# A change to a kernel

A Trainium2 kernel in Tile for eight cores. Each change is traced through the code before it is run; then its result is given, and at the end why.

## The inputs

From the reference program:

~~~python
kernel_name = 'mk_macaron_d1_jaxref_r8_68ff08'
_drawn_inputs = setup_float32
def setup_float32(seed: int=0):
    np.random.seed(seed)
    _w = jnp.asarray
    def _L0_attn_setup():
        import jax, jax.numpy as jnp
        import numpy as np
        D_MODEL = 128
        N_HEADS = 16
        D_K = D_MODEL // N_HEADS
        THETA = 10000.0
        def _rope(x, pos):
            half = D_K // 2
            inv_freq = THETA ** (-jnp.arange(0, half, dtype=jnp.float32) * 2.0 / D_K)
            ang = pos[:, None].astype(jnp.float32) * inv_freq[None, :]
            cos, sin = (jnp.cos(ang), jnp.sin(ang))
            x1, x2 = (x[..., 0::2], x[..., 1::2])
            r1 = x1 * cos - x2 * sin
            r2 = x1 * sin + x2 * cos
            out = jnp.stack([r1, r2], axis=-1).reshape(x.shape)
            return out
        key = jax.random.key(0)
        ks = jax.random.split(key, 5)
        b, s = (4, 256)
        sc = 1.0 / np.sqrt(D_MODEL)
        return {'x': jax.random.normal(ks[0], (b, s, D_MODEL), dtype=jnp.float32), 'Wq': jax.random.normal(ks[1], (D_MODEL, D_MODEL), dtype=jnp.float32) * sc, 'Wk': jax.random.normal(ks[2], (D_MODEL, D_MODEL), dtype=jnp.float32) * sc, 'Wv': jax.random.normal(ks[3], (D_MODEL, D_MODEL), dtype=jnp.float32) * sc, 'Wo': jax.random.normal(ks[4], (D_MODEL, D_MODEL), dtype=jnp.float32) * sc}
    _L0_attn_in = _L0_attn_setup()
    def _L0_ffn_setup():
        import jax, jax.numpy as jnp
        import numpy as np
        B, S, D, F, E = (4, 256, 128, 512, 8)
        LN_EPS = 1e-05
        key = jax.random.key(0)
        ks = jax.random.split(key, 6)
        sc = 0.02
        return {'x': jax.random.normal(ks[0], (B, S, D), dtype=jnp.float32), 'Wr': jax.random.normal(ks[1], (D, E), dtype=jnp.float32) * sc, 'br': jnp.zeros((E,), jnp.float32), 'ln_g': jnp.ones((D,), jnp.float32), 'ln_b': jnp.zeros((D,), jnp.float32), 'W1': jax.random.normal(ks[2], (E, D, F), dtype=jnp.float32) * sc, 'b1': jnp.zeros((E, F), jnp.float32), 'W2': jax.random.normal(ks[3], (E, F, D), dtype=jnp.float32) * sc, 'b2': jnp.zeros((E, D), jnp.float32)}
    _L0_ffn_in = _L0_ffn_setup()
    _d = {'L0_attn_x': _L0_attn_in['x'], 'L0_attn_Wq': _L0_attn_in['Wq'], 'L0_attn_Wk': _L0_attn_in['Wk'], 'L0_attn_Wv': _L0_attn_in['Wv'], 'L0_attn_Wo': _L0_attn_in['Wo'], 'L0_ffn_Wr': _L0_ffn_in['Wr'], 'L0_ffn_br': _L0_ffn_in['br'], 'L0_ffn_ln_g': _L0_ffn_in['ln_g'], 'L0_ffn_ln_b': _L0_ffn_in['ln_b'], 'L0_ffn_W1': _L0_ffn_in['W1'], 'L0_ffn_b1': _L0_ffn_in['b1'], 'L0_ffn_W2': _L0_ffn_in['W2'], 'L0_ffn_b2': _L0_ffn_in['b2']}
    _x0 = _d['L0_attn_x']
    _d['L0_attn_x'] = jax.random.normal(jax.random.fold_in(jax.random.key(0), 1), (4, 1024, 128), dtype=_x0.dtype)
    del _x0
    return _d
def setup_float32(seed=0):
    import zlib
    import numpy as np
    out = dict(_drawn_inputs(seed))
    spreads = {'L0_ffn_br': (0.0, 0.381),
     'L0_ffn_ln_g': (1.0, 0.6),
     'L0_ffn_ln_b': (0.0, 0.8),
     'L0_ffn_b1': (0.0, 0.8),
     'L0_ffn_b2': (0.0, 0.452)}
    factors = {'L0_ffn_Wr': 2.753, 'L0_ffn_W1': 4.869, 'L0_ffn_W2': 3.81}
    for name, (base, spread) in spreads.items():
        noise = np.random.default_rng([zlib.crc32(name.encode()), seed]).standard_normal(out[name].shape)
        drawn = base * np.exp(spread * noise) if base else spread * noise
        out[name] = jnp.asarray(drawn.astype(out[name].dtype))
    for name, factor in factors.items():
        out[name] = (out[name] * factor).astype(out[name].dtype)
    return out
def setup_inputs():
    return {k: jnp.asarray(v).astype(jnp.bfloat16) for k, v in setup_float32(0).items()}
~~~

## The kernel

This version passes the check below. Parts that the changes do not touch are left out, as marked.

~~~python
import numpy as np
import ml_dtypes
import concourse.bass as bass
import concourse.tile as tile
from concourse import mybir
from concourse.replica_groups import get_cc_xor_peer_info
BF = mybir.dt.bfloat16
F32 = mybir.dt.float32
I32 = mybir.dt.int32
A = mybir.AluOpType
F = mybir.ActivationFunctionType
X = mybir.AxisListType.X
ET = mybir.EngineType
POOL = ET.Pool
EPS = 1e-5
E = 8
NEG = -1.0e30
SCALE = 1.0 / float(np.sqrt(8.0))
SAFE = 75.0
def input_shard_spec():
    return {"L0_attn_x": (("core_a", "core_b"), None, None)}
def _tables():
    ident = np.eye(128, dtype=np.float32)
    p = np.arange(128)
    desc = np.tile(8.0 - np.arange(8, dtype=np.float32)[None, :], (128, 1))
# ... lines 26 to 46 left out
def _peer(arm, r_to):
    me = arm.logical
    tgt = me - me % 8 + r_to
    return get_cc_xor_peer_info(me, me ^ tgt, node_id_4=arm.node_id_4)
INF = float("inf")
def _merge(streams, fill, t0=0.0):
    t = t0
    live = []
    for g in streams:
        live.append([g, next(g)])
    while live:
        best, bready = None, INF
        for ent in live:
            r = ent[1][0]
            r = r() if callable(r) else r
            if r <= t:
                best = ent
                break
            if r < bready:
                bready, best = r, ent
        else:
            assert bready < INF, "all streams blocked"
            fill(bready - t)
            t = bready
        cost = best[1][1]
        start = t
        t = t + cost
        try:
            best[1] = best[0].send(start)
        except StopIteration:
            live.remove(best)
    return t
def kernel(tc, ins, outs):
# ... lines 80 to 87 left out
    PS = bass.MemoryType.PSUM
    with (
        tc.tile_pool(name="const", bufs=1) as cp,
        tc.tile_pool(name="work", bufs=2) as wp,
        tc.tile_pool(name="pp", bufs=12) as ppool,
        tc.tile_pool(name="psS", bufs=2, space=PS) as psS,
        tc.tile_pool(name="psO", bufs=1, space=PS) as psO,
        tc.tile_pool(name="psM", bufs=3, space=PS) as psM,
    ):
# ... lines 97 to 99 left out
        xall = cp.tile([128, 4, 128], BF, name="xall")
        warm = cp.tile([128, 1], F32, name="warm")
# ... lines 102 to 104 left out
        cb = cp.tile([128, 768], BF, name="cb")
        nc.scalar.dma_start(out=cb[:, 0:128], in_=cb_d[:, 0:128])
        wr_b = cp.tile([128, 8], BF, name="wr_b")
        nc.scalar.dma_start(out=wr_b[:], in_=ins["L0_ffn_Wr"][:, :])
        cf = cp.tile([128, 280], F32, name="cf")
        nc.scalar.dma_start(out=cf[:], in_=cf_d[:, :])
        warm2 = cp.tile([128, 1], F32, name="warm2")
        nc.scalar.activation(warm2[:], warm[:], F.Exp)
        sel = cp.tile([128, 1024], BF, name="sel")
        nc.gpsimd.memset(sel[:], 0.0)
        gb_b = cp.tile([128, 2], BF, name="gb_b")
        nc.gpsimd.dma_start(out=gb_b[:, 0:1], in_=ins["L0_ffn_ln_g"][:].rearrange("(p o) -> p o", o=1))
        nc.gpsimd.dma_start(out=gb_b[:, 1:2], in_=ins["L0_ffn_ln_b"][:].rearrange("(p o) -> p o", o=1))
        br_b = cp.tile([128, 8], BF, name="br_b")
        nc.gpsimd.dma_start(out=br_b[:], in_=ins["L0_ffn_br"][:].partition_broadcast(128))
        nc.gpsimd.dma_start(out=sel[0:8, :], in_=sel_d[:, :])
        b1r = cp.tile([128, 512], BF, name="b1r")
        nc.gpsimd.memset(b1r[:], 0.0)
        b2r = cp.tile([8, 128], BF, name="b2r")
        dum = cp.tile([128, 512], BF, name="dum")
# ... lines 125 to 128 left out
        for q in range(4):
            a = cp.tile([128, 2, 512], BF, name=f"w1_{q}")
            nc.sync.dma_start(out=a[:], in_=ins["L0_ffn_W1"][2 * q : 2 * q + 2, :, :].rearrange("e d f -> d e f"))
            w1.append(a)
        w2t = [cp.tile([128, 4, 4, 128], BF, name=f"w2_{q}") for q in range(2)]
        wqkvo = cp.tile([128, 4, 128], BF, name="wqkvo")
# ... lines 135 to 140 left out
        ct = cp.tile([128, 1088], BF, name="ct")
# ... lines 142 to 151 left out
        nhalf = cp.tile([128, 8], F32, name="nhalf")
        nc.vector.memset(nhalf[:], -0.5)
        eighth = cp.tile([128, 1], F32, name="eighth")
        nc.vector.memset(eighth[:], 0.125)
        one4 = cp.tile([128, 1], F32, name="one4")
        nc.vector.memset(one4[:], 1.0)
        powd = cp.tile([128, 1], F32, name="powd")
        nc.gpsimd.tensor_tensor(out=powd[:], in0=one4[:], in1=nhalf[:, 0:1], op=A.pow)
        ln2 = cp.tile([128, 1], F32, name="ln2")
        nc.vector.memset(ln2[:], float(np.log(2.0)))
        QK = [cp.tile([128, 3, 128], BF, name=f"QK{t}") for t in range(4)]
        V = [cp.tile([128, 2, 16, 9], BF, name=f"V{t}") for t in range(4)]
        G = [cp.tile([128, 8, 128], BF, name=f"G{t}") for t in range(4)]
        x1 = [cp.tile([128, 128], F32, name=f"x1_{t}") for t in range(4)]
        x2 = [cp.tile([128, 128], F32, name=f"x2_{t}") for t in range(4)]
# ... lines 167 to 169 left out
        wr = cp.tile([128, 8], F32, name="wr")
        nc.scalar.copy(wr[:], wr_b[:])
        gb = cp.tile([128, 2], F32, name="gb")
        nc.scalar.copy(gb[:], gb_b[:])
        br = cp.tile([128, 8], F32, name="br")
        nc.scalar.copy(br[:], br_b[:])
        def dummy(n):
            dp = psO.tile([128, 512], F32, name="dp", tag="o")
            for _ in range(n):
                nc.tensor.matmul(dp[:], lhsT=dum[:, 0:128], rhs=dum[:], start=True, stop=True)
        def bankM():
            return psM.tile([128, 512], F32, name="bm", tag="m")
        def router(lps, sc, nt):
            small = lambda nm: wp.tile([128, nt, 8], F32, name=nm, tag=f"{nm}{nt}")
# ... lines 184 to 188 left out
            m2 = wp.tile([128, nt], F32, name="m2", tag=f"m2{nt}")
            mx = wp.tile([128, nt], F32, name="mx", tag=f"mx{nt}")
            ssum = wp.tile([128, nt], F32, name="ssum", tag=f"ssum{nt}")
            rs = wp.tile([128, nt], F32, name="rs", tag=f"rs{nt}")
            oh = wp.tile([128, nt, 8], BF, name="oh", tag=f"oh{nt}")
            ghb = wp.tile([128, nt, 8], BF, name="ghb", tag=f"ghb{nt}")
# ... lines 195 to 201 left out
            else:
                L = small("L")
# ... lines 204 to 211 left out
            def gate():
                nc.gpsimd.tensor_tensor(out=ex[:], in0=L2[:], in1=bc(mx[:]), op=A.subtract)
                nc.scalar.activation(ex2[:], ex[:], F.Exp, bias=ln2[:])
                nc.vector.reduce_sum(out=ssum[:], in_=ex2[:], axis=X)
                nc.vector.reciprocal(out=rs[:], in_=ssum[:])
                nc.vector.tensor_tensor(out=ohg[:], in0=oh[:], in1=bc(rs[:]), op=A.mult)
                nc.gpsimd.tensor_tensor(out=ghb[:], in0=oh[:], in1=bc(rs[:]), op=A.mult)
                return ohg
            def gate_t(gT):
                gp = psM.tile([8, 512], BF, name="gtp", tag="m")
                for i in range(nt):
                    nc.tensor.transpose(gp[:, i * 128 : i * 128 + 128], ghb[:, i, :], identb)
                nc.vector.tensor_copy(out=gT, in_=gp[:, 0 : nt * 128])
            return oh, gate, gate_t
        ev = {}
        def at_ev(*names):
            return lambda: max(ev.get(n, INF) for n in names)
        def layers(nt, ohT, gT, xm_of, ohg_of, finish, hpool, act, pre=None, gate_t=None):
            N = nt * 128
            per = 512 // N
            if hpool is psS:
                hb = psS.tile([128, 4, N], F32, name="hps", tag="S")
                hv = [hb[:, c, :] for c in range(4)]
            else:
                bks = [bankM() for _ in range(4 // per)]
                hv = [bks[c // per][:, (c % per) * N : (c % per) * N + N] for c in range(4)]
            u = N * 0.0005
            yield (0.0, 4 * u)
            for c in range(4):
                nc.tensor.matmul(hv[c], lhsT=b1r[:, c::4], rhs=ohT, start=(c % per == 0), stop=False, skip_group_check=True)
            for e in range(8):
                if pre is not None:
                    yield from pre(e)
                if e == 6 and gate_t is not None:
                    yield (0.0, 0.1 * nt)
                    gate_t()
                t = yield (0.0, 4 * u)
                for c in range(4):
                    nc.tensor.matmul(hv[c], lhsT=w1[e // 2][:, e % 2, c::4], rhs=xm_of(e), start=False, stop=(e == 7), skip_group_check=True)
            hs = wp.tile([128, 4, N], BF, name="hs", tag=f"hs{nt}")
            for k in range(4 // per):
                src = hv[k * per].rearrange("p n -> p n") if per == 1 else None
                if hpool is psS:
                    src = hb[:, k * per : k * per + per, :]
                else:
                    src = bks[k][:].rearrange("p (c n) -> p c n", c=per)
                if act and k % 2 == 0:
                    nc.scalar.activation(hs[:, k * per : k * per + per, :], src, F.Relu)
                else:
                    nc.vector.tensor_scalar(out=hs[:, k * per : k * per + per, :], in0=src, scalar1=0.0, scalar2=None, op0=A.max)
            rdy = t + 4 * u + (1.0 if act or nt == 1 else 1.6)
            for i in range(nt):
                sl = slice(i * 128, i * 128 + 128)
                ysel = wp.tile([128, 8, 128], BF, name="ysel")
                for hf in range(2):
                    yp = None
                    for c in range(4):
                        t = yield (rdy, 0.26)
                        if c == 0:
                            yp = bankM()
                        nc.tensor.matmul(yp[:], lhsT=hs[:, c, sl], rhs=w2t[hf][:, :, c, :], start=(c == 0), stop=(c == 3))
                    nc.vector.tensor_tensor(
                        out=ysel[:, 4 * hf : 4 * hf + 4, :], in0=yp[:].rearrange("p (e d) -> p e d", e=4),
                        in1=ohg_of(i)[:, 4 * hf : 4 * hf + 4].unsqueeze(2).to_broadcast([128, 4, 128]), op=A.mult,
                    )
                t = yield (t + 1.2, 0.6)
                yb = bankM()[:, 0:128]
                nc.tensor.matmul(yb, lhsT=gT[:, sl], rhs=b2r[:], start=True, stop=False)
                for e in range(8):
                    nc.tensor.matmul(yb, lhsT=identb, rhs=ysel[:, e, :], start=False, stop=(e == 7))
                finish(i, yb, t + 0.6)
        xm1 = cp.tile([128, 8, 512], BF, name="xm1")
        ohT1 = cp.tile([128, 512], BF, name="ohT1")
        nc.vector.memset(ohT1[:], 0.0)
        ohT2 = cp.tile([128, 2, 256], BF, name="ohT2")
        nc.gpsimd.memset(ohT2[:], 0.0)
        gT1 = cp.tile([8, 512], BF, name="gT1")
        def front():
            dummy(9)
            wps = bankM()
            nc.tensor.matmul(wps[:, 0:8], lhsT=cmat, rhs=wr[:], start=True, stop=True)
            wrc = cp.tile([128, 2, 8], BF, name="wrc")
            nc.scalar.copy(wrc[:, 0, :], wps[:, 0:8])
            xtp = psS.tile([128, 4, 128], BF, name="xtp", tag="S")
            for i in range(4):
                nc.tensor.transpose(xtp[:, i, :], xall[:, i, :], identb)
            xT = cp.tile([128, 512], BF, name="xT")
            nc.scalar.copy(xT[:], xtp[:].rearrange("p a b -> p (a b)"))
            mv = wp.tile([128, 4, 2], F32, name="mv4")
            ab = wp.tile([128, 2, 4], F32, name="ab4")
            rr = wp.tile([128, 2, 4], F32, name="rr4")
            sts = wp.tile([128, 4, 6], F32, name="st4")
# ... lines 304 to 307 left out
            nc.vector.tensor_scalar(out=ab[:, 0, :], in0=mv[:, :, 1], scalar1=EPS, scalar2=None, op0=A.add)
            nc.gpsimd.tensor_tensor(out=rr[:, 0, :], in0=ab[:, 0, :], in1=nhalf[:, 0:4], op=A.pow)
            nc.vector.tensor_scalar(out=ab[:, 1, :], in0=mv[:, :, 1], scalar1=1.0 + EPS, scalar2=EPS * EPS, op0=A.mult, op1=A.add)
            nc.gpsimd.tensor_tensor(out=rr[:, 1, :], in0=ab[:, 1, :], in1=nhalf[:, 0:4], op=A.pow)
            nc.vector.tensor_tensor(out=wrc[:, 1, :], in0=wps[:, 0:8], in1=wrc[:, 0, :], op=A.subtract)
            dummy(3)
# ... lines 314 to 317 left out
            dummy(10)
            oh, gate, gate_t = router(lps, rr[:, 0, :], 4)
            nb = wp.tile([128, 4], F32, name="nb4")
            nc.gpsimd.tensor_tensor(out=nb[:], in0=mv[:, :, 0], in1=rr[:, 1, :], op=A.mult)
            nbn = wp.tile([128, 4], F32, name="nbn4")
            nc.gpsimd.tensor_scalar(out=nbn[:], in0=nb[:], scalar1=-1.0, scalar2=None, op0=A.mult)
            zc = cp.tile([128, 4, 128], BF, name="zc")
            for i in range(2):
# ... lines 326 to 330 left out
            otp = psM.tile([8, 4, 128], BF, name="otp", tag="m")
# ... lines 332 to 334 left out
            xnT = cp.tile([128, 512], BF, name="xnT4")
            ztp = psS.tile([128, 4, 128], BF, name="ztp", tag="S")
# ... lines 337 to 341 left out
            mk = cp.tile([128, 4, 512], BF, name="mk4")
            def masks(e):
                if e == 0:
                    for k in range(3):
                        yield from mask1(k)
                elif e + 2 < 8:
                    yield from mask1(e + 2)
            def mask1(e):
                yield (0.0, 0.3)
                mp = bankM()
                nc.tensor.matmul(mp[:], lhsT=sel[:, e * 128 : e * 128 + 128], rhs=ohT1[:], start=True, stop=True)
                if e % 2 == 0:
                    nc.vector.tensor_tensor(out=xm1[:, e, :], in0=mp[:], in1=xnT[:], op=A.mult)
                else:
                    nc.scalar.copy(mk[:, e // 2, :], mp[:])
                    nc.vector.tensor_tensor(out=xm1[:, e, :], in0=mk[:, e // 2, :], in1=xnT[:], op=A.mult)
            return gate, masks, lambda: gate_t(gT1[:])
        wT = cp.tile([128, 5, 128], BF, name="wT")
        woT = [cp.tile([64, 2, 128], BF, name=f"woT{h}") for h in range(2)]
        def prep_w():
            t = yield (1.0, 0.4)
            pw = psM.tile([128, 4, 128], BF, name="pw", tag="m")
            for i in range(3):
                nc.tensor.transpose(pw[:, i, :], wqkvo[:, i, :], identb)
            for i, dst in ((0, 0), (1, 1), (2, 4)):
                nc.scalar.copy(wT[:, dst, :], pw[:, i, :])
            for i in range(2):
                sv = pw[:, i, :].rearrange("p (i two) -> p i two", two=2)
                dv = wT[:, 2 + i, :].rearrange("p (i two) -> p i two", two=2)
                nc.scalar.mul(dv[:, :, 0], sv[:, :, 1], -1.0)
                nc.scalar.copy(dv[:, :, 1], sv[:, :, 0])
            wop = cp.tile([128, 2, 64], BF, name="wop")
            wov = wqkvo[:, 3, :].rearrange("p (j two d) -> p two j d", two=2, d=8)
            for par in range(2):
                nc.scalar.copy(wop[:, par, :].rearrange("p (j d) -> p j d", d=8), wov[:, par])
            t = yield (t + 1.8, 0.2)
            pw2 = psM.tile([64, 2, 128], BF, name="pw2", tag="m")
            for par in range(2):
                nc.tensor.transpose(pw2[:, par, :], wop[:, par, :], identb)
            nc.scalar.copy(woT[0][:], pw2[:])
            nc.scalar.copy(woT[1][:], pw2[:])
            ev["w"] = t + 1.0
        def qkv(t):
            now = yield (at_ev(("x1", t), "w"), 0.0)
            st = wp.tile([128, 6], F32, name="st")
            nc.vector.bn_stats(out=st[:], in_=x1[t][:])
            mv = wp.tile([128, 2], F32, name="mvq")
            nc.vector.bn_aggr(out=mv[:], in_=st[:])
            ab = wp.tile([128, 1], F32, name="ab2")
            nc.vector.tensor_scalar(out=ab[:], in0=mv[:, 1:2], scalar1=EPS, scalar2=None, op0=A.add)
            rr = wp.tile([128, 1], F32, name="rr2")
            nc.gpsimd.tensor_tensor(out=rr[:], in0=ab[:], in1=nhalf[:, 0:1], op=A.pow)
            xa = wp.tile([128, 128], BF, name="xa")
            nc.vector.tensor_scalar(out=xa[:], in0=x1[t][:], scalar1=mv[:, 0:1], scalar2=rr[:, 0:1], op0=A.subtract, op1=A.mult)
            now = yield (now + 1.5, 0.1)
            xps = psM.tile([128, 128], BF, name="xps", tag="m")
            nc.tensor.transpose(xps[:], xa[:], identb)
            xaT = wp.tile([128, 128], BF, name="xaT")
            nc.scalar.copy(xaT[:], xps[:])
            now = yield (now + 0.6, 0.45)
            qk = psM.tile([128, 4, 128], F32, name="qk", tag="m")
            for i in range(4):
                nc.tensor.matmul(qk[:, i, :], lhsT=wT[:, i, :], rhs=xaT[:], start=True, stop=True)
            vp = psM.tile([64, 2, 128], F32, name="vp", tag="m")
            for hb in range(2):
                nc.tensor.matmul(vp[:, hb, :], lhsT=xaT[:, 64 * hb : 64 * hb + 64], rhs=wT[:, 4, :], start=True, stop=True)
            t1 = wp.tile([128, 2, 128], F32, name="t1")
            t2 = wp.tile([128, 2, 128], F32, name="t2")
            cos = ct[:, t * 128 : t * 128 + 128].unsqueeze(1).to_broadcast([128, 2, 128])
            sin = ct[:, 512 + t * 128 : 640 + t * 128].unsqueeze(1).to_broadcast([128, 2, 128])
            nc.vector.tensor_tensor(out=t1[:], in0=qk[:, 0:2, :], in1=cos, op=A.mult)
            nc.vector.tensor_tensor(out=t2[:], in0=qk[:, 2:4, :], in1=sin, op=A.mult)
            nc.vector.tensor_tensor(out=QK[t][:, 0:2, :], in0=t1[:], in1=t2[:], op=A.add)
            nc.scalar.copy(V[t][0:64, :, :, 0:8], vp[:].rearrange("p s (h d) -> p s h d", d=8))
            for arm in tc.SwitchCoreId([POOL], n=128):
                pi = _peer(arm, (arm.logical % 8) ^ 1)
                kw = dict(remote_sem=cc.sems[t], pid=pi.peer_pid, routing_id=pi.peer_routing_id, dma_engine_mask=pi.peer_dma_mask)
                cc.remote_dma(QK[t][:, 2, :], QK[t][:, 1, :], **kw)
                cc.remote_dma(V[t][64:128], V[t][0:64], **kw)
            ev["own", t] = now + 0.45 + 1.0
            ev["kv", t] = now + 0.45 + 1.2 + 2.5
        hblkb = cp.tile([128, 16], BF, name="hblkb")
        nc.scalar.copy(hblkb[:], hblk)
        kq = cp.tile([16, 1], F32, name="kq")
        def key_bound():
            now = yield (at_ev("w"), 0.1)
            gp = bankM()[:, 0:128]
            nc.tensor.matmul(gp, lhsT=wT[:, 1, :], rhs=wT[:, 1, :], start=True, stop=True)
            gc = cp.tile([128, 128], F32, name="gc")
            nc.vector.tensor_scalar(out=gc[:], in0=gp, scalar1=1.0e3, scalar2=-1.0e3, op0=A.min, op1=A.max)
            gs = cp.tile([128, 128], BF, name="gs")
            nc.gpsimd.tensor_tensor(out=gs[:], in0=gc[:], in1=bmask, op=A.mult)
            now = yield (now + 1.2, 0.1)
            g2 = bankM()[:, 0:128]
            nc.tensor.matmul(g2, lhsT=gs[:], rhs=gs[:], start=True, stop=True)
            g2s = cp.tile([128, 128], BF, name="g2s")
            nc.vector.tensor_copy(out=g2s[:], in_=g2)
            now = yield (now + 0.8, 0.1)
            g4 = bankM()[:, 0:128]
            nc.tensor.matmul(g4, lhsT=g2s[:], rhs=g2s[:], start=True, stop=True)
            g4s = cp.tile([128, 128], F32, name="g4s")
            nc.vector.tensor_copy(out=g4s[:], in_=g4)
            g8 = cp.tile([128, 128], F32, name="g8")
            nc.gpsimd.tensor_tensor(out=g8[:], in0=g4s[:], in1=g4s[:], op=A.mult)
            rsum = cp.tile([128, 1], F32, name="rsum")
            nc.vector.reduce_sum(out=rsum[:], in_=g8[:], axis=X)
            now = yield (now + 2.5, 0.1)
            hp = bankM()
            nc.tensor.matmul(hp[0:16, 0:1], lhsT=hblk, rhs=rsum[:], start=True, stop=True)
            tr8 = cp.tile([16, 1], F32, name="tr8")
            nc.vector.tensor_copy(out=tr8[:], in_=hp[0:16, 0:1])
            root = cp.tile([16, 1], F32, name="root")
            nc.gpsimd.tensor_tensor(out=root[:], in0=tr8[:], in1=eighth[0:16, :], op=A.pow)
            big = cp.tile([16, 1], F32, name="big")
            nc.gpsimd.tensor_scalar(out=big[:], in0=root[:], scalar1=500.0, scalar2=1.0e25, op0=A.is_ge, op1=A.mult)
            nc.gpsimd.tensor_tensor(out=kq[:], in0=root[:], in1=big[:], op=A.add)
        mxs = cp.tile([16, 4], F32, name="mxs")
        def guard(half):
            for t in (2 * half, 2 * half + 1):
                now = yield (at_ev(("own", t)), 0.0)
                sq = wp.tile([128, 128], BF, name="sq")
                nc.vector.tensor_tensor(out=sq[:], in0=QK[t][:, 0, :], in1=QK[t][:, 0, :], op=A.mult)
                now = yield (now + 0.4, 0.07)
                nps = bankM()[0:16, 0:128]
                nc.tensor.matmul(nps, lhsT=hblkb[:], rhs=sq[:], start=True, stop=True)
                nc.vector.reduce_max(out=mxs[:, t : t + 1], in_=nps, axis=X)
            pr = wp.tile([16, 1], F32, name="pr")
            nc.vector.scalar_tensor_tensor(
                out=pr[:], in0=mxs[:, 2 * half + 1 : 2 * half + 2], scalar=mxs[:, 2 * half : 2 * half + 1], in1=kq[:], op0=A.max, op1=A.mult
            )
            now = yield (now + 0.8, 0.05)
            bp = bankM()
            nc.tensor.matmul(bp[0:1, 0:16], lhsT=pr[:], rhs=cf[0:16, 0:16], start=True, stop=True)
            bm_ = wp.tile([1, 1], F32, name="bmx")
            nc.vector.reduce_max(out=bm_[:], in_=bp[0:1, 0:16], axis=X)
            fl = wp.tile([1, 1], I32, name="fl")
            nc.vector.tensor_scalar(out=fl[:], in0=bm_[:], scalar1=(SAFE / SCALE) ** 2 / 128.0, scalar2=None, op0=A.is_gt)
            for t in (2 * half, 2 * half + 1):
                cc.wait_inc(cc.sems[t], 32, acquire=[QK[t][:, 2, :], V[t][64:128]])
            yield (max(now + 0.6, ev["kv", 2 * half + 1]), 0.8)
            v = nc.values_load(fl[0:1, 0:1], min_val=0, max_val=1)
            with tc.If(v > 0):
                true_max(half)
        def build_bq(s, eng):
            t, hb = s // 2, s % 2
            bq = wp.tile([128, 8, 64], BF, name="bq", bufs=4)
            eng.tensor_tensor(
                out=bq[:], in0=QK[t][:, 0, 64 * hb : 64 * hb + 64].unsqueeze(1).to_broadcast([128, 8, 64]), in1=m8, op=A.mult
            )
            return bq
        def op_view(ob, hb):
            return ob[:, 144 * hb : 144 * hb + 144].rearrange("p (j v) -> p j v", v=18)
        def normalise(ob, sfx=""):
            at = wp.tile([128, 2, 8, 8], BF, name="at", tag="at" + sfx)
            rz = wp.tile([128, 2, 8], F32, name="rz", tag="rz" + sfx)
            ov = ob[:, 0:288].rearrange("p (s j v) -> p s j v", s=2, v=18)
            for par in range(2):
                ps_ = slice(64 * par, 64 * par + 64)
                nc.vector.reciprocal(out=rz[ps_, :, :], in_=ov[ps_, :, :, 9 * par + 8])
                nc.vector.tensor_tensor(
                    out=at[ps_, :, :, :], in0=ov[ps_, :, :, 9 * par : 9 * par + 8], in1=rz[ps_, :, :].unsqueeze(3).to_broadcast([64, 2, 8, 8]), op=A.mult
                )
            return at
        def proj_t(ob, at, sfx=""):
            aps = ob[0:64, 288:416].bitcast(BF).rearrange("p (s q) -> p s q", s=2)
            for hb in range(2):
                nc.tensor.transpose(aps[:, hb, :], at[:, hb].rearrange("p j d -> p (j d)"), identb)
            aT = wp.tile([64, 2, 128], BF, name="aT", tag="aT" + sfx)
            nc.vector.tensor_copy(out=aT[:], in_=aps)
            return aT
        def proj_o(ob, aT, w):
            wps = ob[:, 0:128]
            for hb in range(2):
                hs_ = slice(64 * hb, 64 * hb + 64)
                for par in range(2):
                    nc.tensor.matmul(wps[hs_, :], lhsT=aT[:, hb, 64 * par : 64 * par + 64], rhs=w[:, par, :], start=(par == 0), stop=(par == 1), skip_group_check=True)
            return wps
        def true_max(half):
            n = 4 * half + 4
            mb = cp.tile([128, n + 3, 2, 64], BF, name=f"mb{half}")
            nc.vector.memset(mb[:, 0 : n - 1], 0.0)
            nc.vector.memset(mb[:, n : n + 3], NEG)
            nc.vector.tensor_copy(out=mb[:, n - 1], in_=cmask.unsqueeze(1).to_broadcast([128, 2, 64]))
            mbf = mb[:].rearrange("p n a q -> p (n a q)")
            bqz = cp.tile([128, 4, 16, 64], BF, name=f"bqz{half}")
            osb = cp.tile([128, 4, 8, 18], F32, name=f"osb{half}")
            nc.vector.memset(bqz[:], 0.0)
            for k in range(4):
                s = 4 * half + k
                qs = QK[s // 2][:, 0, 64 * (s % 2) : 64 * (s % 2) + 64]
                for g in range(2):
                    gs = slice(64 * g, 64 * g + 64)
                    nc.vector.tensor_tensor(
                        out=bqz[gs, k, 8 * g : 8 * g + 8, :], in0=qs[gs].unsqueeze(1).to_broadcast([64, 8, 64]), in1=m8[gs], op=A.mult
                    )
            bqf = bqz[:].rearrange("p k h q -> p (k h q)")
            osf = osb[:].rearrange("p k j v -> p (k j v)")
            with tc.For_i(0, 32) as i:
                j2 = (i % 8) * 2
                mo = i // 8 * 128
                sp = psS.tile([128, 1024], F32, name="slp", tag="S")
                for kt in range(n):
                    blk = sp[:, kt * 128 : kt * 128 + 128]
                    nc.tensor.matmul(blk, lhsT=mbf[:, bass.ds((kt + 3) * 128 - mo, 128)], rhs=identb, start=True, stop=False, skip_group_check=True)
                    for o in range(2):
                        nc.tensor.matmul(
                            blk[:, 64 * o : 64 * o + 64], lhsT=bqf[:, bass.ds(i * 128, 128)],
                            rhs=QK[kt // 2][:, 1 + o, 64 * (kt % 2) : 64 * (kt % 2) + 64], start=False, stop=True, skip_group_check=True,
                        )
                mx = wp.tile([128, 1], F32, name="smx")
                nc.vector.reduce_max(out=mx[:], in_=sp[:, 0 : n * 128], axis=X)
                nm = wp.tile([128, 1], F32, name="snm")
                nc.vector.tensor_scalar(out=nm[:], in0=mx[:], scalar1=-SCALE, scalar2=None, op0=A.mult)
                pe = wp.tile([128, 1024], BF, name="spe", bufs=1)
                nc.scalar.activation(pe[:, 0 : n * 128], sp[:, 0 : n * 128], F.Exp, scale=SCALE, bias=nm[:])
                acc = sp[:, 512:530]
                for kt in range(n):
                    tp = sp[:, 64 * kt : 64 * kt + 64].bitcast(BF)
                    nc.tensor.transpose(tp, pe[:, kt * 128 : kt * 128 + 128], identb)
                    pT = wp.tile([128, 128], BF, name="spT")
                    nc.vector.tensor_copy(out=pT[:], in_=tp)
                    nc.tensor.matmul(
                        acc, lhsT=pT[:], rhs=V[kt // 2][:, kt % 2, bass.ds(j2, 2), :], start=(kt == 0), stop=(kt == n - 1), skip_group_check=True,
                    )
                nc.vector.tensor_copy(out=osf[:, bass.ds(i * 18, 18)], in_=acc)
            for i, t in enumerate((2 * half, 2 * half + 1)):
                ob = psS.tile([128, 512], F32, name="obt", tag="S")
                at = normalise(osb[:, 2 * i : 2 * i + 2].rearrange("p s j v -> p (s j v)"), "s")
                wps = proj_o(ob, proj_t(ob, at, "s"), woT[half])
                nc.vector.tensor_tensor(out=x1[t][:], in0=wps, in1=x1[t][:], op=A.add)
            for t in (2 * half, 2 * half + 1):
                nc.vector.memset(QK[t][:, 0, :], 0.0)
            nc.vector.memset(woT[half][:], 0.0)
        ob_of = {}
        def attention(half):
            units = [(s, kt) for s in range(4 * half, 4 * half + 4) for kt in range(s + 1)]
            bqs = {}
            pts = {}
            eend = {}
            ns = npv = 0
            act = 0.0
            now = yield (at_ev(("guard", half)), 0.0)
            bqt = {}
            for k, s in enumerate(range(4 * half, 4 * half + 4)):
                e0 = nc.vector if k == 0 else nc.gpsimd
                bqs[s] = build_bq(s, e0)
                bqt[s] = now + (0.6 if k == 0 else 1.4 * k)
            n = len(units)
            def rs():
                if ns >= n or ns >= npv + 10:
                    return INF
                r = bqt[units[ns][0]]
                return max(r, eend[ns - 2] + 0.05) if ns >= 2 else r
            def rp():
                if npv >= ns:
                    return INF
                s, kt = units[npv]
                r = eend[npv] + 0.1
                if kt == 0 and s % 2 == 0 and s > 0:
                    r = max(r, ev.get(("ob", s // 2 - 1), INF))
                return r
            while npv < n:
                nxt_s = rs() <= rp()
                now = yield ((lambda: min(rs(), rp())), 0.3 if nxt_s else 0.24)
                if rs() <= now:
                    s, kt = units[ns]
                    tk, hk = kt // 2, kt % 2
                    sp = psS.tile([128, 2, 512], F32, name="sp", tag="S")
                    for g in range(2):
                        if kt == s:
                            nc.tensor.matmul(
                                sp[:, g, :], lhsT=identb, rhs=cmask.unsqueeze(1).to_broadcast([128, 8, 64]), start=True, stop=False, skip_group_check=True
                            )
                    for g in range(2):
                        for o in range(2):
                            nc.tensor.matmul(
                                sp[64 * o : 64 * o + 64, g, :],
                                lhsT=QK[tk][64 * g : 64 * g + 64, 1 + o, 64 * hk : 64 * hk + 64],
                                rhs=bqs[s][64 * g : 64 * g + 64, :, :],
                                start=(kt != s), stop=True, skip_group_check=True,
                            )
                    pt = ppool.tile([128, 16, 64], BF, name="pt")
                    nc.scalar.activation(pt[:], sp[:].rearrange("p g f -> p (g f)"), F.Exp, scale=SCALE)
                    pts[ns] = pt
                    act = max(act, now + 0.3 + 0.25) + 1.06
                    eend[ns] = act
                    ns += 1
                else:
                    s, kt = units[npv]
                    tk, hk, t = kt // 2, kt % 2, s // 2
                    if kt == 0 and s % 2 == 0:
                        ob_of[t] = psO.tile([128, 512], F32, name="ob", tag="o")
                    op = op_view(ob_of[t], s % 2)
                    pt = pts.pop(npv)
                    for j in range(8):
                        nc.tensor.matmul(
                            op[:, j, :], lhsT=pt[:, 2 * j : 2 * j + 2, :], rhs=V[tk][:, hk, 2 * j : 2 * j + 2, :],
                            start=(kt == 0 and j == 0 and s % 2 == 0), stop=(kt == s), skip_group_check=True,
                        )
                    npv += 1
                    if s % 2 == 1 and kt == s:
                        ev["pv", t] = now + 0.4
        def fin_att(t):
            now = yield (at_ev(("pv", t)), 0.0)
            ob = ob_of[t]
            at = normalise(ob)
            now = yield (now + 1.0, 0.15)
            aT = proj_t(ob, at)
            now = yield (now + 0.55, 0.2)
            wps = proj_o(ob, aT, woT[t // 2])
            nc.vector.tensor_tensor(out=x2[t][:], in0=wps, in1=x1[t][:], op=A.add)
            ev["ob", t] = now + 0.6
            ev["x2", t] = now + 0.6
        def moe2(tiles):
            nt = len(tiles)
            N = 128 * nt
            now = yield (at_ev(*[("x2", t) for t in tiles]), 0.0)
            mv = wp.tile([128, nt, 2], F32, name="mv", tag=f"mv{nt}")
            for i, tt in enumerate(tiles):
                st = wp.tile([128, 6], F32, name="st")
                nc.vector.bn_stats(out=st[:], in_=x2[tt][:])
                nc.vector.bn_aggr(out=mv[:, i, :], in_=st[:])
            ab = wp.tile([128, 2, nt], F32, name="ab", tag=f"ab{nt}")
            nc.vector.tensor_scalar(out=ab[:, 0, :], in0=mv[:, :, 1], scalar1=1.0 + EPS, scalar2=EPS * EPS, op0=A.mult, op1=A.add)
            nc.vector.tensor_scalar(out=ab[:, 1, :], in0=mv[:, :, 1], scalar1=EPS, scalar2=None, op0=A.add)
            rr = wp.tile([128, 2, nt], F32, name="rr", tag=f"rr{nt}")
            nc.gpsimd.tensor_tensor(out=rr[:], in0=ab[:], in1=nhalf[:, 0 : 2 * nt].rearrange("p (a b) -> p a b", a=2), op=A.pow)
            z = wp.tile([128, nt, 128], F32, name="z", tag=f"z{nt}")
            for i, tt in enumerate(tiles):
                nc.vector.tensor_scalar(
                    out=z[:, i, :], in0=x2[tt][:], scalar1=mv[:, i, 0:1], scalar2=rr[:, 0, i : i + 1], op0=A.subtract, op1=A.mult
                )
            sA = wp.tile([128, nt], F32, name="sA", tag=f"sA{nt}")
            nc.gpsimd.tensor_tensor(out=sA[:], in0=rr[:, 1, :], in1=ab[:, 0, :], op=A.mult)
            sB = wp.tile([128, nt], F32, name="sB", tag=f"sB{nt}")
            nc.gpsimd.tensor_tensor(out=sB[:], in0=sA[:], in1=rr[:, 0, :], op=A.mult)
            now = yield (now + 1.0 + 0.9 * nt, 0.27 * nt)
            zps = bankM()
            for i in range(nt):
                nc.tensor.transpose(zps[:, i * 128 : i * 128 + 128], z[:, i, :], identf)
            zT = wp.tile([128, N], F32, name="zT", tag=f"zT{nt}")
            nc.vector.tensor_copy(out=zT[:], in_=zps[:, 0:N])
            xnT = wp.tile([128, N], BF, name="xnT", tag=f"xnT{nt}")
            nc.vector.tensor_scalar(out=xnT[:], in0=zps[:, 0:N], scalar1=gb[:, 0:1], scalar2=gb[:, 1:2], op0=A.mult, op1=A.add)
            now = yield (now + 0.3 * nt + 0.7, 0.1 * nt)
            lps = bankM()[:, 0 : 8 * nt].rearrange("p (i e) -> p i e", e=8)
            for i in range(nt):
                nc.tensor.matmul(lps[:, i, :], lhsT=zT[:, i * 128 : i * 128 + 128], rhs=wr[:], start=True, stop=True)
            oh, gate, gate_t = router(lps, sB[:] if nt > 1 else sB[:, 0:1], nt)
            now = yield (now + 1.5, 0.1 * nt)
            otp = psM.tile([8, 512], BF, name="otp", tag="m")
            for i in range(nt):
                nc.tensor.transpose(otp[:, i * 128 : i * 128 + 128], oh[:, i, :], identb)
            ohT = ohT2[:, tiles[0] % 2 if nt == 1 else 0, 0:N] if nt == 1 else ohT2[:, 1, :]
            nc.vector.tensor_copy(out=ohT[0:8, :], in_=otp[:, 0:N])
            gT = wp.tile([8, N], BF, name="gT", tag=f"gT{nt}")
            ohg = gate()
            xm = wp.tile([128, 8, N], BF, name="xm", tag=f"xm{nt}", bufs=1 if nt > 1 else 2)
            ne = 512 // N
            rdy = [now + 0.7]
            xmr = {}
            def masks(e):
                if e % ne == 0:
                    n0 = e if e == 0 else e + ne
                    for e0 in ([0, ne] if e == 0 else [e + ne]):
                        if e0 >= 8:
                            continue
                        t = yield (rdy[0], 0.3)
                        mp = bankM()[:].rearrange("p (e n) -> p e n", e=ne)
                        for k in range(ne):
                            nc.tensor.matmul(mp[:, k, :], lhsT=sel[:, (e0 + k) * 128 : (e0 + k) * 128 + 128], rhs=ohT, start=True, stop=True)
                        nc.vector.tensor_tensor(
                            out=xm[:, e0 : e0 + ne, :], in0=mp, in1=xnT[:].unsqueeze(1).to_broadcast([128, ne, N]), op=A.mult
                        )
                        xmr[e0] = t + 1.2
                    yield (xmr[e], 0.0)
            def finish(i, yb, te):
                t = tiles[i]
                nc.vector.tensor_tensor(out=G[t][:, 0, :], in0=yb, in1=x2[t][:], op=A.add)
                gather(t)
            yield from layers(nt, ohT, gT[:], lambda e: xm[:, e, :], lambda i: ohg[:, i, :], finish, psM, False, masks, lambda: gate_t(gT[:]))
        def gather(t):
            for arm in tc.SwitchCoreId([POOL], n=128):
                me = arm.logical % 8
                if me == 0:
                    tot = 0
                    for r in range(1, 8):
                        a = get_cc_xor_peer_info(arm.logical + r, r, node_id_4=arm.node_id_4)
                        tot += bin(a.peer_dma_mask).count("1")
                    cc.wait_inc(cc.sems[4 + t], tot, acquire=[G[t][:, 1:8, :]])
                else:
                    pi = _peer(arm, 0)
                    cc.remote_dma(
                        G[t][:, me, :], G[t][:, 0, :], remote_sem=cc.sems[4 + t],
                        pid=pi.peer_pid, routing_id=pi.peer_routing_id, dma_engine_mask=pi.peer_dma_mask,
                    )
            ov = out[:, :, :].rearrange("b (t h c j) d -> t h c j b d", t=4, h=2, c=2)
            for h in range(2):
                for c in range(2):
                    nc.sync.dma_start(out=ov[t, h, c], in_=G[t][64 * h : 64 * h + 64, c::2, :])
        shared = [QK[t][:, 2, :] for t in range(4)] + [V[t][64:128] for t in range(4)] + [G[t][:, 1:8, :] for t in range(4)]
        with tc.collective(replica_groups=[list(range(8))], shared_outs=shared, sems=8) as cc:
            def fin1(half):
                def f(i, yb, te):
                    t = 2 * half + i
                    nc.vector.tensor_tensor(out=x1[t][:], in0=yb, in1=xall[:, t, :], op=A.add)
                    ev["x1", t] = te + 0.4
                return f
            with tc.manual_schedule(engines={ET.PE, ET.DVE, ET.Activation}):
                gate1, masks1, gt1 = front()
            with tc.manual_schedule(engines={ET.PE, ET.Activation}):
                ohg1 = gate1()
                A_, B_ = slice(0, 256), slice(256, 512)
                def m1b():
                    yield (0.0, 0.0)
                    yield from layers(2, ohT1[:, B_], gT1[:, B_], lambda e: xm1[:, e, B_], lambda i: ohg1[:, 2 + i, :], fin1(1), psS, True)
                def guards():
                    yield from guard(0)
                    ev["guard", 0] = 0.0
                    yield from guard(1)
                    ev["guard", 1] = 0.0
                def moe2s():
                    yield from moe2([0, 1])
                    yield from moe2([2])
                    yield from moe2([3])
                def fill(gap):
                    if not ob_of:
                        if gap > 0.5:
                            dummy(int(gap / 0.3))
                    elif ("x2", max(ob_of)) not in ev:
                        ob = ob_of[max(ob_of)]
                        for _ in range(int(gap * 0.7 / 0.045)):
                            nc.tensor.matmul(ob[:, 416:512], lhsT=dum[:, 0:128], rhs=dum[:, 0:96], start=False, stop=False, skip_group_check=True)
                _merge([
                    attention(0), attention(1), fin_att(0), fin_att(1), fin_att(2), fin_att(3), guards(),
                    qkv(0), qkv(1), qkv(2), qkv(3),
                    layers(2, ohT1[:, A_], gT1[:, A_], lambda e: xm1[:, e, A_], lambda i: ohg1[:, i, :], fin1(0), psS, True, masks1, gt1),
                    prep_w(), key_bound(), m1b(), moe2s(),
                ], fill)
~~~

## The check

Each version is built for the chip and then run in the instruction-level simulator with its race detector on. The run must end, and the outputs must be finite and agree with the reference within bounds. A version can fail by a data race, a semaphore race, a deadlock, NaN or inf, wrong values, a read of memory that it has not written, or a refusal by the build. The simulator fills memory that was never written with NaN and refuses most reads of bytes that still belong to an earlier tile. Tile gives a tile its slot at its first write; tiles of one tag take their slots in the order in which the code first writes them, while other ready work may be reordered; a deadlock over slots is found when the kernel is built. The race detector takes semaphore waits and drains, with what follows from them, as order. Queue order serves between TensorE's matmuls and transposes, except in the row-tile case below; on another engine it does not order a compute instruction's write after an earlier compute instruction's read, whatever the distance. It also counts as data races, when nothing orders them, two engines on one PSUM bank and 32-partition quadrant, reads included; two matmuls from different row tiles of one tiling mode into one bank and quadrant; and two Pool instructions in which different Q7 cores both read or both write the same 16 partitions, the cores being counted from each operand's start partition. A wait on an engine's compute instruction covers its earlier compute instructions. Most reads of SBUF or PSUM bytes last written under another tensor's name are refused, padding included.

## Change 1, to the kernel above

~~~diff
--- before.py
+++ after.py
@@ -381,6 +381,7 @@
             nc.scalar.copy(woT[0][:], pw2[:])
             nc.scalar.copy(woT[1][:], pw2[:])
             ev["w"] = t + 1.0
+        sqs = {}
         def qkv(t):
             now = yield (at_ev(("x1", t), "w"), 0.0)
             st = wp.tile([128, 6], F32, name="st")
@@ -405,6 +406,10 @@
             vp = psM.tile([64, 2, 128], F32, name="vp", tag="m")
             for hb in range(2):
                 nc.tensor.matmul(vp[:, hb, :], lhsT=xaT[:, 64 * hb : 64 * hb + 64], rhs=wT[:, 4, :], start=True, stop=True)
+            sq = wp.tile([128, 128], BF, name="sq")
+            nc.scalar.activation(sq[:], qk[:, 0, :], F.Square)
+            sqs[t] = sq
+            ev["sq", t] = now + 0.45 + 0.5
             t1 = wp.tile([128, 2, 128], F32, name="t1")
             t2 = wp.tile([128, 2, 128], F32, name="t2")
             cos = ct[:, t * 128 : t * 128 + 128].unsqueeze(1).to_broadcast([128, 2, 128])
@@ -455,15 +460,13 @@
             big = cp.tile([16, 1], F32, name="big")
             nc.gpsimd.tensor_scalar(out=big[:], in0=root[:], scalar1=500.0, scalar2=1.0e25, op0=A.is_ge, op1=A.mult)
             nc.gpsimd.tensor_tensor(out=kq[:], in0=root[:], in1=big[:], op=A.add)
+        bqs = {}
         mxs = cp.tile([16, 4], F32, name="mxs")
         def guard(half):
             for t in (2 * half, 2 * half + 1):
-                now = yield (at_ev(("own", t)), 0.0)
-                sq = wp.tile([128, 128], BF, name="sq")
-                nc.vector.tensor_tensor(out=sq[:], in0=QK[t][:, 0, :], in1=QK[t][:, 0, :], op=A.mult)
-                now = yield (now + 0.4, 0.07)
+                now = yield (at_ev(("sq", t)), 0.07)
                 nps = bankM()[0:16, 0:128]
-                nc.tensor.matmul(nps, lhsT=hblkb[:], rhs=sq[:], start=True, stop=True)
+                nc.tensor.matmul(nps, lhsT=hblkb[:], rhs=sqs[t][:], start=True, stop=True)
                 nc.vector.reduce_max(out=mxs[:, t : t + 1], in_=nps, axis=X)
             pr = wp.tile([16, 1], F32, name="pr")
             nc.vector.scalar_tensor_tensor(
@@ -479,12 +482,14 @@
             for t in (2 * half, 2 * half + 1):
                 cc.wait_inc(cc.sems[t], 32, acquire=[QK[t][:, 2, :], V[t][64:128]])
             yield (max(now + 0.6, ev["kv", 2 * half + 1]), 0.8)
+            for k in range(4):
+                bqs[4 * half + k] = build_bq(4 * half + k, nc.vector if k == 0 else nc.gpsimd)
             v = nc.values_load(fl[0:1, 0:1], min_val=0, max_val=1)
             with tc.If(v > 0):
                 true_max(half)
         def build_bq(s, eng):
             t, hb = s // 2, s % 2
-            bq = wp.tile([128, 8, 64], BF, name="bq", bufs=4)
+            bq = wp.tile([128, 8, 64], BF, name="bq", bufs=8)
             eng.tensor_tensor(
                 out=bq[:], in0=QK[t][:, 0, 64 * hb : 64 * hb + 64].unsqueeze(1).to_broadcast([128, 8, 64]), in1=m8, op=A.mult
             )
@@ -569,23 +574,18 @@
                 at = normalise(osb[:, 2 * i : 2 * i + 2].rearrange("p s j v -> p (s j v)"), "s")
                 wps = proj_o(ob, proj_t(ob, at, "s"), woT[half])
                 nc.vector.tensor_tensor(out=x1[t][:], in0=wps, in1=x1[t][:], op=A.add)
-            for t in (2 * half, 2 * half + 1):
-                nc.vector.memset(QK[t][:, 0, :], 0.0)
+            for k in range(4):
+                nc.vector.memset(bqs[4 * half + k][:], 0.0)
             nc.vector.memset(woT[half][:], 0.0)
         ob_of = {}
         def attention(half):
             units = [(s, kt) for s in range(4 * half, 4 * half + 4) for kt in range(s + 1)]
-            bqs = {}
             pts = {}
             eend = {}
             ns = npv = 0
             act = 0.0
             now = yield (at_ev(("guard", half)), 0.0)
-            bqt = {}
-            for k, s in enumerate(range(4 * half, 4 * half + 4)):
-                e0 = nc.vector if k == 0 else nc.gpsimd
-                bqs[s] = build_bq(s, e0)
-                bqt[s] = now + (0.6 if k == 0 else 1.4 * k)
+            bqt = {s: now + 0.5 * (k > 0) + 1.2 * k for k, s in enumerate(range(4 * half, 4 * half + 4))}
             n = len(units)
             def rs():
                 if ns >= n or ns >= npv + 10:
@@ -602,7 +602,7 @@
                 return r
             while npv < n:
                 nxt_s = rs() <= rp()
-                now = yield ((lambda: min(rs(), rp())), 0.3 if nxt_s else 0.24)
+                now = yield ((lambda: min(rs(), rp())), 0.5 if nxt_s else 0.24)
                 if rs() <= now:
                     s, kt = units[ns]
                     tk, hk = kt // 2, kt % 2
@@ -655,6 +655,7 @@
         def moe2(tiles):
             nt = len(tiles)
             N = 128 * nt
+            last = 3 in tiles
             now = yield (at_ev(*[("x2", t) for t in tiles]), 0.0)
             mv = wp.tile([128, nt, 2], F32, name="mv", tag=f"mv{nt}")
             for i, tt in enumerate(tiles):
@@ -692,7 +693,7 @@
             otp = psM.tile([8, 512], BF, name="otp", tag="m")
             for i in range(nt):
                 nc.tensor.transpose(otp[:, i * 128 : i * 128 + 128], oh[:, i, :], identb)
-            ohT = ohT2[:, tiles[0] % 2 if nt == 1 else 0, 0:N] if nt == 1 else ohT2[:, 1, :]
+            ohT = ohT2[:, tiles[0] // 2, 0:N]
             nc.vector.tensor_copy(out=ohT[0:8, :], in_=otp[:, 0:N])
             gT = wp.tile([8, N], BF, name="gT", tag=f"gT{nt}")
             ohg = gate()
@@ -719,7 +720,7 @@
                 t = tiles[i]
                 nc.vector.tensor_tensor(out=G[t][:, 0, :], in0=yb, in1=x2[t][:], op=A.add)
                 gather(t)
-            yield from layers(nt, ohT, gT[:], lambda e: xm[:, e, :], lambda i: ohg[:, i, :], finish, psM, False, masks, lambda: gate_t(gT[:]))
+            yield from layers(nt, ohT, gT[:], lambda e: xm[:, e, :], lambda i: ohg[:, i, :], finish, psS if last else psM, last, masks, lambda: gate_t(gT[:]))
         def gather(t):
             for arm in tc.SwitchCoreId([POOL], n=128):
                 me = arm.logical % 8
@@ -762,11 +763,10 @@
                     ev["guard", 1] = 0.0
                 def moe2s():
                     yield from moe2([0, 1])
-                    yield from moe2([2])
-                    yield from moe2([3])
+                    yield from moe2([2, 3])
                 def fill(gap):
-                    if not ob_of:
-                        if gap > 0.5:
+                    if not ob_of or ("x2", 3) in ev:
+                        if gap > 0.4:
                             dummy(int(gap / 0.3))
                     elif ("x2", max(ob_of)) not in ev:
                         ob = ob_of[max(ob_of)]
~~~

### Trace

1. Hunks in order.
 - `sqs = {}`, and in `qkv` a new `sq` tile (pool `wp`, tag `sq`, 2 slots, 256 B) written by `nc.scalar.activation(sq[:], qk[:, 0, :], F.Square)` from the PSUM tile `qk`; new event `("sq", t)`.
 - `guard`: its own square is removed, and the matmul reads `sqs[t]`. The four `bq` tiles are built before the `tc.If`.
 - `build_bq`: tag `bq` goes from 4 to 8 slots.
 - `true_max`: zeroes the `bqs` tiles instead of `QK[t][:, 0, :]`.
 - `attention`: no local builds; `bqt` is a formula; the S cost is 0.5.
 - `moe2`: `last`, `ohT2[:, tiles[0] // 2, 0:N]`, hidden banks in `psS` with `act=True` for the last call; calls are `[0,1]` and `[2,3]`.
 - `fill`: `dummy` also after `("x2", 3)`.

2. Legality and value of the new square. ScalarE reads fp32 PSUM and writes bf16 SBUF, which the engine allows. `qk[:, 0, :]` is written by the `i == 0` matmul with `wT[:, 0, :]`, earlier in the same chunk. It is q before rotation, where the old operand was q after it. The printed rotation multiplies `qk[:, 0:2]` by cos and `qk[:, 2:4]` by sin, the latter using weights swapped and negated pairwise by `prep_w`. Each pair keeps its norm if the tables are a true cos and sin (the table lines are left out, and the reference uses RoPE). The per-head sum is therefore the same up to rounding, and it feeds only the threshold flag `fl`. No output changes unless the flag flips.

3. Is there a bank conflict on `qk`? ScalarE reads the bank, then VectorE reads it for `t1` and `t2`. The Trainium skill's PSUM page counts reads against reads as collisions in one bank and quadrant. Here both accesses name one tile, `qk`, and Tile serialises any same-bank pair of two engines within a tensor. `vp` is another slot, hence another bank.

4. Slots of tag `sq`. Can `sq(2)` wait for a matmul that comes later on PE? PE and Activation keep code order, so this could be a deadlock. `sq(2)` needs the release of `sq(0)`, whose last reader is the guard matmul for t=0. That matmul is ready at qkv(0)'s third-chunk start plus 0.95, and `guards()` stands before every `qkv` in the merge list. With X0 the time of `("x1", 0)`, the guard matmul falls near X0+3.1, while `sq(2)` is written at X2+2.1.
 X2 comes from `m1b`, which is listed after the first `layers` and has nine 0.512 chunks plus eight 0.26 chunks and the sum to emit, mostly in that stream's gaps. X2 thus lies several units past X0. The same spacing holds for `sq(3)` and the t=1 matmul. While guard(0) waits for `kv`, only `sq(2)` and `sq(3)` are live: two tiles in two slots.

5. Event keys. `guard` reads `ev["kv", 2 * half + 1]` after the `("sq", t)` waits. No yield separates `ev["sq", t]` from `ev["kv", t]` in `qkv`, so the key exists and the remote DMAs are already in the code before `cc.wait_inc`. The removed `own` wait was only an emission gate; no semaphore went with it.

6. `bq` built in `guard`. `QK[t][:, 0, :]` for all four units was written by the VectorE add in `qkv`, for t = 2·half and 2·half+1, both emitted already. k=0 runs on VectorE, k=1..3 on Pool, all SBUF, all from partition 0, so each Q7 core keeps its own partitions. Eight tiles take eight slots: s=0..3, then 4..7 with no reuse, so guard(1) cannot wait on attention(0) for a `bq` slot. Growth is 4 KiB, while the one-tile tags leave, `xm1` alone 2 × 2048 B. No sum is needed.
 `build_bq` and `true_max` are closures bound before any generator runs.

7. The `If` body. `true_max` still copies `QK[t][:, 0, :]` into `bqz`, then zeroes four `bqs` tiles built before the block, on VectorE. The attention matmuls read them after the block, and Tile tracks write after write against Pool. Leaving row 0 of `QK` unzeroed matters only if someone reads it later: the square moved to `qk`, and the builds precede the block. Zero `bq` still gives finite scores, and `woT[half]` is zero as well.

8. Attention's interleaving. `attention(1)` may emit S while `attention(0)` has tiles pending, and `pt` has 12 slots. Could 13 be live, with a PV stuck behind? Attention(0) has 10 units; `rs` holds S to `eend[ns - 2]`, so about three stay unconsumed. Attention(1) cannot do PV until `("ob", 1)`, and stops at 10 ahead. Guard(1) follows guard(0) and needs X3 + 6.2 for its `kv`, so attention(1) starts perhaps seven units after attention(0) begins. Attention(0) needs about 11 to 12 units. Around five to eight tiles of attention(1) accumulate before `ob`, and by then attention(0) has drained its own. The 0.5 cost slows the second stream further. The estimate stays below 12, though it is an estimate and not a proof.

9. `psM` during moe2([0,1]). Two hidden banks are held, leaving one slot; mask, gate and guard banks are each read by VectorE within their chunk, so one slot rotates. `qk` plus `vp` would also pass through it, since `qk`'s readers, Square included, do not need `vp`. A mid-flight `yp` of `m1b` as the third holder is the bad case, but `m1b` precedes `moe2s` in the list, and moe2 spends over five units after `x2` before taking its banks.

10. moe2([2,3]). `tiles[0] // 2` gives 0 and 1, and `ohT2` is `[128, 2, 256]` with N = 256, so both slices fit; rows 8..127 were zeroed by the Pool memset. `hb` is `[128, 4, 256]` fp32, 4096 B, two banks, exactly one `psS` slot. `start` is set at c=0 and c=2, the first matmul of each bank, b1 first. Relu goes k=0 on ScalarE and k=1 on VectorE over separate banks. `psS` is free of attention's needs: `("x2", 3)` comes after the last PV. `xm2` has one slot, and moe2([0,1])'s matmuls all precede in PE order. `finish` handles t=2 then t=3, each with its own `G[t]` and `sems[4 + t]`.

11. `fill` with `dummy` after `("x2", 3)`. The `dp` tile takes the single `psO` slot once `ob_of[3]` is released. Its last reader is the VectorE add into `x2[3]`, emitted before the event was set, depending only on earlier PE work. A gap above 0.4 gives n ≥ 1, so `dp` is always written. The other branch is no longer reached after that event, so `ob_of[3]` gets no late access.

12. Weighing. No certain fault appears. The nearest possible ones are slot deadlocks (`sq`, `pt`, `psM`) depending on merge timing, all estimated with margin. The riskiest new access is `lhsT=hblkb[:], rhs=sqs[t][:]` across streams with two `sq` slots; `guards()` ahead of `qkv` in the `_merge` list, with the `("sq", t)` event, closes it. The forecast is that the version should pass.

Verdict before the run: it passes the check (chance of passing: 84 in 100).

### Result

The version read memory that it had not written, or went out of bounds.

~~~text
concourse.bass_interp.WorkerFailure: Worker process crashed during simulation: 1 (exit code 1), 2 (exit code 1), 3 (exit code 1), 6 (exit code 1), 8 (exit code 1)
Worker 1 raised RuntimeError: Attempt to read data for sbuf tensor kq_217 (id: 62) accessed memory that's uninitialized
(The other workers' errors are in this exception's `raised`, and on stderr.)
~~~

## Trying a fix

Worker 1 read kq_217 (id 62), the tile `kq`, before any write; workers 2, 3, 6 and 8 also crashed, but their texts are not shown. `kq` is written only by the last line of `key_bound`, three timed yields after "w". The reader is `scalar_tensor_tensor` in `guard`, emitted with no yield after the second norm matmul. No event joins them, and `guards()` precedes `key_bound()` in `_merge`. Formerly that code came at the second tile's `own` plus 0.4, at least 1.85 after its qk chunk; `at_ev(("sq", t))` brings it to 0.95, ahead of the `kq` write. Tile cannot make a read wait for a write traced later. A repair must fix emission order: an event set after the write and awaited just before the read, which keeps the early square.

~~~diff
--- before.py
+++ after.py
@@ -461,4 +461,5 @@
             nc.gpsimd.tensor_scalar(out=big[:], in0=root[:], scalar1=500.0, scalar2=1.0e25, op0=A.is_ge, op1=A.mult)
             nc.gpsimd.tensor_tensor(out=kq[:], in0=root[:], in1=big[:], op=A.add)
+            ev["kq"] = now + 1.0
         bqs = {}
         mxs = cp.tile([16, 4], F32, name="mxs")
@@ -469,4 +470,5 @@
                 nc.tensor.matmul(nps, lhsT=hblkb[:], rhs=sqs[t][:], start=True, stop=True)
                 nc.vector.reduce_max(out=mxs[:, t : t + 1], in_=nps, axis=X)
+            now = yield (at_ev("kq"), 0.0)
             pr = wp.tile([16, 1], F32, name="pr")
             nc.vector.scalar_tensor_tensor(
~~~

The key does not exist until the write of `kq` has been traced, so both guards now read it afterwards and Tile orders the pair. `key_bound` waits only on "w", so no cycle of events arises. Both norm matmuls still precede the new wait, so `sq(2)` and `sq(3)` find slots. No tile or byte is added. The remaining risk is the altered merge order, with the 12 `pt` slots or three `psM` slots, and whatever fault the crash hid. Chance of passing: 82 in 100.

The patched version passed the check.

The run confirms that reading `kq` after its traced write cures the fault, though the patched version was not run on a chip. The new yield also keeps the acquire declarations, the `bq` builds and the flag load from being emitted until `key_bound` has finished; the early square stays. Both edits were run together, so the value 1.0 in `ev["kq"]` is not proven on its own.

## Why change 1 failed

Tile orders a read only after writes already traced, and between two generators of `_merge` ready times and list positions decide which line is traced first, unless an event does. Before the change no event joined this pair either: the later `own` gate and the extra yield kept the write first by timing alone. A chip would be harmed too: `kq` would hold stale bytes, so the overflow guard's flag could be wrong in either direction.

The trace in hindsight. No step visited `in1=kq[:]`. Step 5 checked event keys for `guard` and called the removed `own` wait "only an emission gate; no semaphore went with it". In a merged stream the emission gate is what places a read after its write, so that sentence dismissed the deciding protection. Listing guard's operands (among them `hblkb`, `sqs[t]`, `mxs`, `kq`, `cf`) against their writers would have shown that `kq` comes from another generator, with no event, listed after `guards()`, and with at least 4.5 units of pauses following `"w"`.

Step 4 used `guards()` standing before `qkv` as a comfort, yet the same precedence over `key_bound()` gives no protection to `kq`: when both are ready, `guards()` is traced first, and it can also simply be ready earlier. Step 12 then closed the riskiest access on `sqs`, which has an event, and missed the one without. Its statement that the nearest possible faults were slot deadlocks was false: the fault was a read emitted before its write. The conclusion of steps 4, 8 and 9 that no slot deadlock arises held: such a deadlock is found when the kernel is built, and this version reached the simulator. That does not confirm their time estimates. The patched version, which keeps those slot counts, passed.

To carry over. When a change lets one generator of a time-merged schedule become ready earlier, list every tile it reads that another generator writes, and require an explicit event or fixed emission order for each; the dependency tracker cannot order a read before its write has been traced.
